# A change to a kernel

A Trainium2 kernel in raw Bass. Each change is traced through the code before it is run; then its result is given, and at the end why.

## The reference

~~~python
import numpy as np
import jax
import jax.numpy as jnp
def _softmax(x, axis=-1):
    return jax.nn.softmax(x, axis=axis)
def _gelu(x):
    return jax.nn.gelu(x, approximate=True)
def _silu(x):
    return jax.nn.silu(x)
def _sigmoid(x):
    return jax.nn.sigmoid(x)
def _layernorm(x, axis=-1, eps=1e-05):
    m = jnp.mean(x, axis=axis, keepdims=True)
    v = jnp.var(x, axis=axis, keepdims=True)
    return (x - m) / jnp.sqrt(v + eps)
def _scatter_add(tgt, idx, src, axis=0):
    return tgt.at[idx].add(src)
def _segment_sum(src, seg, n):
    return jax.ops.segment_sum(src, seg, n)
kernel_name = 'mk_rec_standalone_d1_rec_r8_76b491'
def setup_inputs(seed: int=0):
    np.random.seed(seed)
    _w = jnp.asarray
    def _rec_inputs():
        import jax
        import jax.numpy as jnp
        _rk = jax.random.key(seed)
        r_x = -9.80646e-05 + 1.00041 * jax.random.normal(jax.random.fold_in(_rk, 1), (512, 256), jnp.float32)
        return r_x
    r_x = _rec_inputs()
    def _L0_rec_setup():
        import jax, jax.numpy as jnp
        import numpy as np
        N_FEATURES = 256
        K_DIM = 16
        BATCH = 256
        key = jax.random.key(seed)
        k1, k2, k3 = jax.random.split(key, 3)
        x = jax.random.normal(k1, (BATCH, N_FEATURES), dtype=jnp.float32)
        w = jax.random.normal(k2, (N_FEATURES,), dtype=jnp.float32)
        v = jax.random.normal(k3, (N_FEATURES, K_DIM), dtype=jnp.float32)
        return {'x': x, 'w': w, 'v': v}
    _L0_rec_all = _L0_rec_setup()
    _L0_rec_in = {k: v for k, v in _L0_rec_all.items() if k in ('w', 'v')}
    del _L0_rec_all
    return {'r_x': r_x, 'L0_rec_w': _L0_rec_in['w'], 'L0_rec_v': _L0_rec_in['v']}
def reference(r_x, L0_rec_w, L0_rec_v):
    import jax
    import jax.numpy as jnp
    def _L0_rec_ref(x, w, v):
        import jax, jax.numpy as jnp
        import numpy as np
        N_FEATURES = 256
        K_DIM = 16
        BATCH = 256
        linear = w * x
        vv = v @ v.T
        inter = jnp.einsum('bi,bj,ij->bij', x, x, vv)
        B = x.shape[0]
        return jnp.concatenate([linear, inter.reshape(B, -1)], axis=1)
    y = _L0_rec_ref(r_x, L0_rec_w, L0_rec_v)
    return y
_drawn_inputs = setup_inputs
def setup_inputs(seed=0):
    import zlib
    import numpy as np
    out = dict(_drawn_inputs(seed))
    spreads = {}
    factors = {'L0_rec_w': 3.971}
    for name, (base, spread) in spreads.items():
        noise = np.random.default_rng([zlib.crc32(name.encode()), seed]).standard_normal(out[name].shape)
        drawn = base * np.exp(spread * noise) if base else spread * noise
        out[name] = jnp.asarray(drawn.astype(out[name].dtype))
    for name, factor in factors.items():
        out[name] = (out[name] * factor).astype(out[name].dtype)
    return out
~~~

## The kernel

This version passes the check below. Lines that stand in the diff are not repeated here, as marked.

~~~python
import concourse.bass as bass
from concourse import mybir
from contextlib import ExitStack
def pairwise_interactions(nc: bass.Bass, x: bass.AP, w: bass.AP, v: bass.AP, out: bass.AP):
    fp32 = mybir.dt.float32
    ALU = mybir.AluOpType
    ACT = mybir.ActivationFunctionType
    P = 128
    B, F = x.shape
    K = v.shape[1]
    H = F // P
    CHUNK = 32
    CHUNKS = B // CHUNK
# ... lines 14 to 20 stand in the diff
    HEAD_STEPS = FOUR + 1
    HEAD_EACH = FOUR // 2
    PER_HEAD = CHUNK // FOUR
    HEAD_BATCHES = HEADS * FOUR
# ... lines 25 to 46 stand in the diff
    linear_out = out[:, 0:F]
    inter_out = out[:, F:F + F * F]
    ctx = ExitStack()
    with ctx:
        def sb(name, shape, dt=fp32):
# ... lines 52 to 58 stand in the diff
        ident = sb("ident", [P, P])
        v_sb = sb("v_sb", [P, H, K])
        head_pick = sb("head_pick", [CHUNK, PER_HEAD, P])
        head_v = sb("head_v", [P, H, FOUR, PAD])
        head_vT = sb("head_vT", [P, F])
        zeros = sb("zeros", [P, P])
# ... lines 65 to 86 stand in the diff
            return o + 1 if n == 0 and o < 2 else HALVED + n * HEAD_EACH + o // 2 + 1
        def load_pair(engine, k, j):
# ... lines 89 to 98 stand in the diff
        v_loaded = sem("v_loaded")
# ... lines 100 to 106 stand in the diff
        head_pick_zeroed = sem("head_pick_zeroed")
        picks_zeroed = sem("picks_zeroed")
        tail_zeroed = sem("tail_zeroed")
        head_pick_ready = sem("head_pick_ready")
        pick_ready = sem("pick_ready")
        mask_step = sem("mask_step")
        mask_ready = sem("mask_ready")
        head_turned = sem("head_turned")
        head_vT_ready = sem("head_vT_ready")
# ... lines 116 to 122 stand in the diff
        spread = sem("spread")
        sides_ready = sem("sides_ready")
        made = sem("made")
        act_moved = sem("act_moved")
        dve_moved = sem("dve_moved")
        stored = [sem(f"stored{j}") for j in range(SLOTS)]
        early_stored = sem("early_stored")
        linear_made = sem("linear_made")
        linear_stored = sem("linear_stored")
        block = ctx.enter_context(nc.Block())
        @block.sync
        def _(sp):
# ... lines 135 to 143 stand in the diff
            for j in range(2):
                sp.wait_ge(act_moved, act_count(0, j))
                sp.wait_ge(dve_moved, dve_count(0, j))
                store_head(0, j, j + 1, early_stored)
            sp.wait_ge(act_moved, act_count(0, 2))
            store_head(0, 2, 3, early_stored)
            sp.wait_ge(dve_moved, dve_count(0, 3))
            store_head(0, 3, 4, stored[0])
            sp.wait_ge(act_moved, act_count(1, 0))
            sp.wait_ge(dve_moved, dve_count(1, 1))
            store_head(1, 0, 2, early_stored)
            sp.wait_ge(act_moved, act_count(1, 2))
            sp.wait_ge(dve_moved, dve_count(1, 3))
            store_head(1, 2, 4, stored[0])
# ... lines 158 to 178 stand in the diff
            pool.wait_ge(ident_zeroed, 1)
            pool.affine_select(out=ident[:, :], in_=ident[:, :], compare_op=ALU.not_equal, fill=1.0,
                               base=0, pattern=[[-1, P]], channel_multiplier=1).then_inc(ident_ready, 1)
            pool.memset(head_pick[:, 1, :], 0.0).then_inc(ident_zeroed, 1)
            pool.wait_ge(ident_zeroed, 2)
            for g0, g1 in ((1, 2), (2, PER_HEAD), (0, 1)):
                if g0 == 2:
                    pool.wait_ge(head_pick_zeroed, 2)
                    pool.wait_ge(v_repeated, 1)
                columns = head_pick[:, g0:g1, :].rearrange("p g (e k) -> p (g e) k", k=PAD)
# ... lines 189 to 200 stand in the diff
                               base=0, pattern=[[-1, CHUNK], [0, K]],
                               channel_multiplier=1).then_inc(pick_ready, 1)
            pool.wait_ge(picks_zeroed, 2)
            for h in range(TILES):
                rows = block_mask[h * TILE:(h + 1) * TILE, :]
                pool.affine_select(out=rows, in_=rows, compare_op=ALU.is_ge, fill=0.0, base=0,
                                   pattern=[[-K, BLOCK]], channel_multiplier=1).then_inc(mask_step, 1)
                pool.wait_ge(mask_step, h + 1)
                pool.affine_select(out=rows, in_=rows, compare_op=ALU.is_ge, fill=0.0, base=K - 1,
                                   pattern=[[K, BLOCK]], channel_multiplier=-1).then_inc(mask_ready, 1)
            pool.wait_ge(mask_ready, TILES)
            pool.wait_ge(w_loaded, DMA)
            pool.wait_ge(x_rows_loaded, DMA)
            pool.tensor_tensor(linear[:, :, :], x_rows[:, :, :],
# ... lines 215 to 229 stand in the diff
                for e in range(FOUR):
                    rows, t = slice(e * PAD, (e + 1) * PAD), e % H
                    mm = pe.matmul(FIRST_HALVES[e][:, 0, :], pair_sides[rows, 0, t::H], pair_sides[rows, 0, :],
                                   start=True, stop=True)
                    if t == H - 1:
                        mm.then_inc(made, 1)
            def make_second_pair():
                pe.wait_ge(pair_sides_ready, 2)
                for t in range(H):
                    for e in range(2):
                        rows = slice(e * PAD, (e + 1) * PAD)
                        mm = pe.matmul(FIRST_WHOLE[e][:, t, :], pair_sides[rows, 1, t::H], pair_sides[rows, 1, :],
                                       start=True, stop=True)
                        if t == H - 1:
                            mm.then_inc(made, 1)
            def head_group(n):
                if n == 1:
                    pe.wait_ge(head_vT_ready, 1)
                else:
                    pe.wait_ge(dve_moved, dve_count(n - 2, 1))
                if n < HEADS - 1:
                    if n == 1:
# ... lines 252 to 263 stand in the diff
                    for e in range(FOUR):
                        if t == 0:
                            if e == 0 and n >= 2:
                                pe.wait_ge(act_moved, act_count(n - 2, 2))
                            if e == 1 and n >= 2:
# ... lines 269 to 274 stand in the diff
                                pe.wait_ge(dve_moved, dve_count(0, 0))
                            if e == 3 and n == 1:
                                pe.wait_ge(act_moved, act_count(0, 1))
                            if e == 3 and n >= 2:
                                pe.wait_ge(act_moved, act_count(n - 1, 0))
                        rows = slice(e * PAD, (e + 1) * PAD)
                        mm = pe.matmul(head_bank(n, 1 + e)[:, t, :], sides[n % 2][rows, t::H], sides[n % 2][rows, :],
# ... lines 282 to 325 stand in the diff
            pe.wait_ge(ident_ready, 1)
            pe.wait_ge(v_repeated, 1)
            for h in range(H):
                tr = pe.transpose(HEAD_TURNED[:, 0, h * P:(h + 1) * P],
                                  head_v[:, h, :, :].rearrange("p e k -> p (e k)"), ident[:, :])
            tr.then_inc(head_turned, 1)
            pe.wait_ge(head_pick_ready, 1)
            pe.wait_ge(x_first_loaded, DMA)
            spread_head(1, FIRST_SPREAD[:, 0, :])
            make_first_pair()
            make_second_pair()
            for n in range(1, HEADS):
# ... lines 338 to 359 stand in the diff
                act.activation(head_out(0)[:, j, 0:F], FIRST_HALVES[2 * j][:, 0, :], ACT.Copy).then_inc(act_moved, 1)
            act.wait_ge(made, 3)
            act.activation(head_out(0)[:, 2, :], FIRST_WHOLE[0][:, :, :].rearrange("p t f -> p (t f)"),
                           ACT.Copy).then_inc(act_moved, 1)
            for n in range(1, HEADS):
                for e in (0, 2):
                    act.wait_ge(made, n * FOUR + (e + 1))
                    act.activation(head_out(n)[:, e, :], head_bank(n, 1 + e)[:, :, :].rearrange("p t f -> p (t f)"),
# ... lines 368 to 386 stand in the diff
            dve.memset(head_v[:, :, :, :], 0.0).then_inc(v_zeroed, 1)
            dve.memset(head_pick[:, 2:PER_HEAD, :], 0.0).then_inc(head_pick_zeroed, 1)
            dve.memset(head_pick[:, 0, :], 0.0).then_inc(head_pick_zeroed, 1)
            dve.wait_ge(v_zeroed, 1)
            dve.wait_ge(v_loaded, DMA)
            dve.tensor_copy(head_v[:, :, :, 0:K], v_sb[:, :, :].rearrange("p h (a k) -> p h a k", a=1)
                            .to_broadcast([P, H, FOUR, K])).then_inc(v_repeated, 1)
            dve.wait_ge(head_turned, 1)
            for k in range(PAIRS):
                dve.wait_ge(x_pair_loaded[k], 2 * DMA)
                rows = slice(0, P if k == 0 else 2 * PAD)
                dve.tensor_tensor(pair_sides[rows, k, :], HEAD_TURNED[rows, 0, :], x_pair[rows, k, :],
# ... lines 399 to 408 stand in the diff
            dve.tensor_tensor(sides[1][:, :], FIRST_SPREAD[:, 0, :], head_vT[:, :], ALU.mult).then_inc(head_sides_ready, 1)
            for j in range(2):
                dve.wait_ge(made, j + 1)
                dve.tensor_copy(head_out(0)[:, j, F:2 * F], FIRST_HALVES[2 * j + 1][:, 0, :]).then_inc(dve_moved, 1)
            dve.wait_ge(made, 4)
            dve.tensor_copy(head_out(0)[:, 3, :], FIRST_WHOLE[1][:, :, :].rearrange("p t f -> p (t f)")).then_inc(dve_moved, 1)
            for n in range(1, HEADS):
                if n >= 2:
                    dve.wait_ge(made, n * FOUR)
                if n < HEADS - 1:
                    dve.wait_ge(head_spread, n + 1)
                    dve.tensor_tensor(sides[(n + 1) % 2][:, :], head_bank(n, 0)[:, 0, :], head_vT[:, :],
# ... lines 421 to 449 stand in the diff
    import concourse.bacc as _bacc
    from concourse import mybir as _mybir
    from concourse.bass_utils import run_bass_kernel_spmd as _run
    nc = _bacc.Bacc("TRN2", target_bir_lowering=False, num_devices=1)
    arrays, args = {}, []
    for name in _INS:
        a = _np.ascontiguousarray(inputs[name])
        arrays[f"in_{name}_dram"] = a
        args.append(nc.dram_tensor(f"in_{name}_dram", a.shape, _mybir.dt.from_np(a.dtype), kind="ExternalInput").ap())
    b, f = inputs['r_x'].shape
    args.append(nc.dram_tensor("out_0_dram", (b, f + f * f), _mybir.dt.float32, kind="ExternalOutput").ap())
    pairwise_interactions(nc, *args)
    r = _run(nc, [arrays], core_ids=[0])
    return r.results[0]["out_0_dram"]
~~~

## The check

Each version is built for the chip and then run in the instruction-level simulator with its race detector on. The run must end, and the outputs must be finite and agree with the reference within bounds. A version can fail by a data race, a semaphore race, a deadlock, NaN or inf, wrong values, a read of memory that it has not written, or a refusal by the build. The simulator fills memory that was never written with NaN and refuses most reads of bytes that still belong to an earlier tile. The race detector takes semaphore waits and drains, with what follows from them, as order. Queue order serves between TensorE's matmuls and transposes, except in the row-tile case below; on another engine it does not order a compute instruction's write after an earlier compute instruction's read, whatever the distance. It also counts as data races, when nothing orders them, two engines on one PSUM bank and 32-partition quadrant, reads included; two matmuls from different row tiles of one tiling mode into one bank and quadrant; and two Pool instructions in which different Q7 cores both read or both write the same 16 partitions, the cores being counted from each operand's start partition. A wait on an engine's compute instruction covers its earlier compute instructions. Most reads of SBUF or PSUM bytes last written under another tensor's name are refused, padding included.

## Change 1, to the kernel above

~~~diff
--- before.py
+++ after.py
@@ -14,7 +14,7 @@
     ROWS = B // P
     BANKS = 8
     DMA = 16
-    SLOTS = 8
+    SLOTS = 4
     PAD = 32
     FOUR = P // PAD
     HEADS = 16
@@ -25,22 +25,25 @@
     PAIRS = FOUR // 2
     HALVED = 1
     TURN_AT = 5
+    SCALES_AT = (8, 10)
     LINEAR_AT = 12
     TILE = 64
     TILES = P // TILE
     BLOCK = TILE // K
-    GROUP = BLOCK * TILES
+    SET = BLOCK * TILES
+    SETS = 2
+    GROUP = SETS * SET
     GROUPS = (B - HEAD_BATCHES) // GROUP
     RUN = 8
     RUNS = F // RUN
-    PER_CHUNK = CHUNK // GROUP
-    LOOP = SLOTS
-    LOOPS = GROUPS // LOOP
-    OUTS = 8
-    MID = OUTS // 2
-    STEPS = OUTS + 1
-    BY_ACT = (0, 3, 4, 6, 7)
-    BY_DVE = (1, 2, 5)
+    STORES = SETS * TILES
+    ROUND = 4
+    ROUNDS = GROUPS // ROUND
+    WIDE = SETS * F
+    UNITS = RUN // 2
+    PAIR = 2
+    MID = 4
+    PLACES = UNITS * TILES + 1
     MADE = HEADS * FOUR
     MOVED = HALVED + HEADS * HEAD_EACH
     WARMING = 5
@@ -52,7 +55,8 @@
             return ctx.enter_context(nc.sbuf_tensor(name, shape, dt))
         def sem(name):
             return ctx.enter_context(nc.semaphore(name))
-        x_sb = sb("x_sb", [CHUNK, (CHUNKS + 1) * F])
+        x_head = sb("x_head", [CHUNK, HEAD_BATCHES // CHUNK, F])
+        x_sets = sb("x_sets", [CHUNK, (ROUNDS + 1) * WIDE])
         x_rows = sb("x_rows", [P, ROWS, F])
         w_rows = sb("w_rows", [P, F])
         linear = sb("linear", [P, ROWS, F])
@@ -65,22 +69,25 @@
         x_pair = sb("x_pair", [P, PAIRS, F])
         pair_sides = sb("pair_sides", [P, PAIRS, F])
         sides = [sb(f"sides{n}", [P, F]) for n in range(2)]
-        pick = sb("pick", [CHUNK, PER_CHUNK, P])
+        pick = sb("pick", [CHUNK, ROUND, P])
         block_mask = sb("block_mask", [P, BLOCK])
-        v_wide = sb("v_wide", [P, H, GROUP, K])
+        v_wide = sb("v_wide", [P, H, SET, K])
         vT = sb("vT", [P, F])
-        vT_blocks = sb("vT_blocks", [P, F, BLOCK])
-        moving = [sb(f"moving{n}", [P, F]) for n in range(2)]
-        fixed = [sb(f"fixed{n}", [P, RUN, RUNS, BLOCK]) for n in range(2)]
-        inter = sb("inter", [P, SLOTS, TILES, RUN * F])
-        bank = [ctx.enter_context(nc.psum_tensor(f"bank{n}", [P, H, F], fp32)) for n in range(BANKS)]
+        fixed = sb("fixed", [P, RUN, RUNS, BLOCK])
+        scales = sb("scales", [P, RUN, B // BLOCK])
+        moving = [sb(f"moving{n}", [P, SETS, F]) for n in range(2)]
+        inter = sb("inter", [P, SLOTS, SETS, TILES, RUN * F])
+        banks = ctx.enter_context(nc.psum_tensor("banks", [P, BANKS, H, F], fp32))
+        bank = [banks[:, n, :, :] for n in range(BANKS)]
         FIRST_SPREAD, FIRST_HALVES, FIRST_WHOLE, HEAD_TURNED = bank[0], bank[1:5], bank[5:7], bank[7]
         FIRST_STEPS = BANKS - 1
         def head_bank(n, pos):
             return bank[(FIRST_STEPS + HEAD_STEPS * (n - 1) + pos) % BANKS]
-        TURNED = head_bank(TURN_AT + 1, 2)
+        def turned_bank(n):
+            return head_bank(n + 1, 2)
         def head_out(n):
-            return inter[:, n // TILES, n % TILES, :].rearrange("p (e f) -> p e f", e=FOUR)
+            at = n % STORES
+            return inter[:, n // STORES, at // TILES, at % TILES, :].rearrange("p (e f) -> p e f", e=FOUR)
         def act_count(n, o):
             return o + 1 if n == 0 and o < 2 else HALVED + n * HEAD_EACH + o // 2 + 1
         def dve_count(n, o):
@@ -89,10 +96,18 @@
             rows = (H if k == 0 else 1) * PAD
             engine.dma_start(x_pair[j * rows:(j + 1) * rows, k, :],
                              x[2 * k + j:2 * k + j + 1, :].to_broadcast([rows, F])).then_inc(x_pair_loaded[k], DMA)
-        def place(o):
-            return o if o < MID else o + 1
-        def bank_at(i, pos):
-            return bank[(FIRST_STEPS + HEAD_STEPS * (HEADS - 1) + STEPS * i + pos) % BANKS]
+        def pair_at(i, place):
+            n = (1 + PLACES * i + place) % (BANKS // PAIR)
+            return banks[:, PAIR * n:PAIR * (n + 1), :, :]
+        def place_of(u, h):
+            return TILES * u + h + (1 if u >= UNITS // 2 else 0)
+        def act_units(m, u):
+            return MOVED + m * UNITS + u + 1
+        def dve_units(m, u):
+            return MOVED + m * UNITS + u + 1
+        def four(m, s, h):
+            n = (m // ROUND * SETS + s) * ROUND + m % ROUND
+            return (HEAD_BATCHES + n * SET) // BLOCK + h
         idle_zeroed = sem("idle_zeroed")
         v_zeroed = sem("v_zeroed")
         v_repeated = sem("v_repeated")
@@ -100,7 +115,8 @@
         w_loaded = sem("w_loaded")
         x_pair_loaded = [sem(f"x_pair_loaded{n}") for n in range(PAIRS)]
         x_first_loaded = sem("x_first_loaded")
-        x_loaded = sem("x_loaded")
+        x_head_loaded = sem("x_head_loaded")
+        x_sets_loaded = sem("x_sets_loaded")
         x_rows_loaded = sem("x_rows_loaded")
         ident_zeroed = sem("ident_zeroed")
         ident_ready = sem("ident_ready")
@@ -116,7 +132,9 @@
         v_wide_ready = sem("v_wide_ready")
         turned = sem("turned")
         vT_ready = sem("vT_ready")
-        blocks_ready = sem("blocks_ready")
+        fixed_ready = sem("fixed_ready")
+        scales_turned = sem("scales_turned")
+        scales_ready = sem("scales_ready")
         head_spread = sem("head_spread")
         pair_sides_ready = sem("pair_sides_ready")
         head_sides_ready = sem("head_sides_ready")
@@ -135,9 +153,10 @@
             sp.dma_start(v_sb[:, :, :], v.rearrange("(h p) k -> p h k", p=P)).then_inc(v_loaded, DMA)
             load_pair(sp, 0, 1)
             load_pair(sp, 1, 1)
-            sp.dma_start(x_sb[:, F:CHUNKS * F].rearrange("p (c f) -> p c f", f=F),
-                         x[CHUNK:B, :].rearrange("(c p) f -> p c f", p=CHUNK)).then_inc(x_loaded, DMA)
+            sp.dma_start(x_head[:, 1, :], x[CHUNK:HEAD_BATCHES, :]).then_inc(x_head_loaded, DMA)
             sp.dma_start(x_rows[:, :, :], x.rearrange("(p c) f -> p c f", c=ROWS)).then_inc(x_rows_loaded, DMA)
+            sp.dma_start(x_sets[:, 0:ROUNDS * WIDE].rearrange("p (n f) -> p n f", f=F),
+                         x[HEAD_BATCHES:B, :].rearrange("(n p) f -> p n f", p=CHUNK)).then_inc(x_sets_loaded, DMA)
             def store_head(n, e0, e1, done):
                 rows = inter_out[n * FOUR + e0:n * FOUR + e1, :]
                 sp.dma_start(rows.rearrange("b (p f) -> p b f", p=P), head_out(n)[:, e0:e1, :]).then_inc(done, DMA)
@@ -158,21 +177,24 @@
             for n in range(2, HEADS):
                 sp.wait_ge(act_moved, act_count(n, 2))
                 sp.wait_ge(dve_moved, dve_count(n, 3))
-                store_head(n, 0, FOUR, stored[n // TILES])
+                store_head(n, 0, FOUR, stored[n // STORES])
                 if n == LINEAR_AT:
                     sp.wait_ge(linear_made, 1)
                     sp.dma_start(linear_out.rearrange("(p c) f -> p c f", c=ROWS), linear[:, :, :]).then_inc(linear_stored, DMA)
             for m in range(GROUPS):
                 for h in range(TILES):
-                    sp.wait_ge(act_moved, MOVED + m * len(BY_ACT) + (4, 5)[h])
-                    sp.wait_ge(dve_moved, MOVED + m * len(BY_DVE) + (2, 3)[h])
-                    b = HEAD_BATCHES + m * GROUP + h * BLOCK
-                    sp.dma_start(inter_out[b:b + BLOCK, :].rearrange("b (q f) -> q b f", q=RUNS),
-                                 inter[:, m % SLOTS, h, :]).then_inc(stored[m % SLOTS], DMA)
+                    if h == 0:
+                        sp.wait_ge(dve_moved, dve_units(m, UNITS - 1))
+                    else:
+                        sp.wait_ge(act_moved, act_units(m, UNITS - 1))
+                    for s in range(SETS):
+                        b = four(m, s, h) * BLOCK
+                        sp.dma_start(inter_out[b:b + BLOCK, :].rearrange("b (q f) -> q b f", q=RUNS),
+                                     inter[:, m % SLOTS, s, h, :]).then_inc(stored[m % SLOTS], DMA)
             sp.wait_ge(linear_stored, DMA)
             sp.wait_ge(early_stored, 4 * DMA)
             for i in range(SLOTS):
-                sp.wait_ge(stored[i], TILES * DMA * (LOOPS + 1))
+                sp.wait_ge(stored[i], STORES * DMA * (ROUNDS + 1))
         @block.gpsimd
         def _(pool):
             pool.memset(ident[:, :], 0.0).then_inc(ident_zeroed, 1)
@@ -189,12 +211,12 @@
                 pool.affine_select(out=columns, in_=columns, compare_op=ALU.not_equal, fill=1.0, base=-FOUR * g0,
                                    pattern=[[-1, (g1 - g0) * FOUR], [0, PAD]],
                                    channel_multiplier=1).then_inc(head_pick_ready, 1)
-            pool.memset(x_sb[:, CHUNKS * F:], 0.0).then_inc(tail_zeroed, 1)
+            pool.memset(x_sets[:, ROUNDS * WIDE:], 0.0).then_inc(tail_zeroed, 1)
             pool.memset(pick[:, :, :], 0.0).then_inc(picks_zeroed, 1)
             pool.memset(block_mask[:, :], 1.0).then_inc(picks_zeroed, 1)
             pool.wait_ge(v_loaded, DMA)
             pool.tensor_copy(v_wide[:, :, :, :], v_sb[:, :, :].rearrange("p h (a k) -> p h a k", a=1)
-                             .to_broadcast([P, H, GROUP, K])).then_inc(v_wide_ready, 1)
+                             .to_broadcast([P, H, SET, K])).then_inc(v_wide_ready, 1)
             pool.wait_ge(picks_zeroed, 1)
             columns = pick[:, :, :].rearrange("p g (e k) -> p (g e) k", k=K)
             pool.affine_select(out=columns, in_=columns, compare_op=ALU.not_equal, fill=1.0,
@@ -215,15 +237,16 @@
                                w_rows[:, :].rearrange("p (a f) -> p a f", a=1).to_broadcast([P, ROWS, F]),
                                ALU.mult).then_inc(linear_made, 1)
             pool.wait_ge(vT_ready, 1)
-            pool.tensor_tensor(vT_blocks[:, :, :],
-                               vT[:, :].rearrange("p (f a) -> p f a", a=1).to_broadcast([P, F, BLOCK]),
-                               block_mask[:, :].rearrange("p (a c) -> p a c", a=1).to_broadcast([P, F, BLOCK]),
-                               ALU.mult).then_inc(blocks_ready, 1)
+            pool.tensor_tensor(fixed[:, :, :, :],
+                               vT[:, :].rearrange("p (q t a) -> p t q a", t=RUN, a=1).to_broadcast([P, RUN, RUNS, BLOCK]),
+                               block_mask[:, :].rearrange("p (a b c) -> p a b c", a=1, b=1)
+                               .to_broadcast([P, RUN, RUNS, BLOCK]),
+                               ALU.mult).then_inc(fixed_ready, 1)
         @block.tensor
         def _(pe):
             def spread_head(n, to):
                 c = n // PER_HEAD
-                pe.matmul(to, head_pick[:, n % PER_HEAD, :], x_sb[:, c * F:(c + 1) * F],
+                pe.matmul(to, head_pick[:, n % PER_HEAD, :], x_head[:, c, :],
                           start=True, stop=True).then_inc(head_spread, 1)
             def make_first_pair():
                 pe.wait_ge(pair_sides_ready, 1)
@@ -252,12 +275,12 @@
                         pe.wait_ge(head_pick_ready, 2)
                     if n == PER_HEAD - 1:
                         pe.wait_ge(head_pick_ready, 3)
-                        pe.wait_ge(x_loaded, DMA)
+                        pe.wait_ge(x_head_loaded, DMA)
                     spread_head(n + 1, head_bank(n, 0)[:, 0, :])
                 else:
                     pe.wait_ge(pick_ready, 1)
-                    pe.matmul(head_bank(n, 0)[:, 0, :], pick[:, 0, :],
-                              x_sb[:, HEAD_BATCHES // CHUNK * F:(HEAD_BATCHES // CHUNK + 1) * F],
+                    pe.wait_ge(x_sets_loaded, DMA)
+                    pe.matmul(head_bank(n, 0).rearrange("p s f -> p (s f)"), pick[:, 0, :], x_sets[:, 0:WIDE],
                               start=True, stop=True).then_inc(spread, 1)
                 pe.wait_ge(head_sides_ready, n)
                 for t in range(H):
@@ -269,6 +292,8 @@
                                 pe.wait_ge(dve_moved, dve_count(n - 2, 3))
                             if e == 1 and n == TURN_AT + 1:
                                 pe.wait_ge(vT_ready, 1)
+                            if e == 1 and n - 1 in SCALES_AT:
+                                pe.wait_ge(scales_ready, SCALES_AT.index(n - 1) + 1)
                             if e == 1 and n == 1:
                                 pe.wait_ge(act_moved, act_count(0, 0))
                             if e == 2 and n == 1:
@@ -282,44 +307,45 @@
                                        start=True, stop=True)
                         if t == H - 1:
                             mm.then_inc(made, 1)
-            def wait_bank(r, i, pos):
-                before = STEPS * i + pos - BANKS
-                m, at = r * LOOP + before // STEPS, before % STEPS
-                if at == MID:
-                    pe.wait_ge(sides_ready, m + 2)
-                    return
-                o = at if at < MID else at - 1
-                more = 1 if before < 0 and o in (MID, MID + 2) else 0
-                if o in BY_ACT:
-                    pe.wait_ge(act_moved, MOVED + m * len(BY_ACT) + BY_ACT.index(o) + 1 + more)
-                else:
-                    pe.wait_ge(dve_moved, MOVED + m * len(BY_DVE) + BY_DVE.index(o) + 1)
             def spread_next(r, i):
-                g = (i + 1) % PER_CHUNK
-                c = HEAD_BATCHES // CHUNK + r * (LOOP // PER_CHUNK) + (i + 1) // PER_CHUNK
-                pe.matmul(bank_at(i, MID)[:, 0, :], pick[:, g, :], x_sb[:, bass.ds(c * F, F)],
+                pe.matmul(pair_at(i, MID)[:, 0, :, :].rearrange("p s f -> p (s f)"), pick[:, (i + 1) % ROUND, :],
+                          x_sets[:, bass.ds((r + (i + 1) // ROUND) * WIDE, WIDE)],
                           start=True, stop=True).then_inc(spread, 1)
-            def make_outputs(r, i, two):
-                for t in (0, 1):
-                    for h in range(TILES):
-                        pos = place(TILES * two + h)
-                        if two == 1 and t == 1 and h == TILES - 1:
-                            wait_bank(r, i, MID)
-                        if t == 0:
-                            wait_bank(r, i, pos)
-                        rows = slice(h * TILE, (h + 1) * TILE)
-                        mm = pe.matmul(bank_at(i, pos)[:, t, :],
-                                       fixed[i % 2][rows, 2 * two + t, :, :].rearrange("p q c -> p (q c)"),
-                                       moving[i % 2][rows, :], start=True, stop=True)
-                        if t == 1:
-                            mm.then_inc(made, 1)
+            def make_step(i, u, n, h):
+                rows = slice(h * TILE, (h + 1) * TILE)
+                mm = pe.matmul(pair_at(i, place_of(u, h))[:, n, :, :].rearrange("p s f -> p (s f)"),
+                               fixed[rows, PAIR * u + n, :, :].rearrange("p q c -> p (q c)"),
+                               moving[i % 2][rows, :, :].rearrange("p s f -> p (s f)"), start=True, stop=True)
+                if n == PAIR - 1:
+                    mm.then_inc(made, 1)
             def make_group(r, i):
-                pe.wait_ge(sides_ready, r * LOOP + i + 1)
-                make_outputs(r, i, 0)
-                make_outputs(r, i, 1)
+                m = r * ROUND + i
+                pe.wait_ge(dve_moved, dve_units(m - 1, 2))
+                make_step(i, 0, 0, 0)
+                pe.wait_ge(act_moved, act_units(m - 1, 2))
+                make_step(i, 0, 0, 1)
+                make_step(i, 0, 1, 0)
+                make_step(i, 0, 1, 1)
+                pe.wait_ge(dve_moved, dve_units(m - 1, 3))
+                make_step(i, 1, 0, 0)
+                pe.wait_ge(act_moved, act_units(m - 1, 3))
+                make_step(i, 1, 0, 1)
+                make_step(i, 1, 1, 0)
+                make_step(i, 1, 1, 1)
+                pe.wait_ge(dve_moved, dve_units(m, 0))
                 spread_next(r, i)
-                make_outputs(r, i, 2)
-                make_outputs(r, i, 3)
+                pe.wait_ge(act_moved, act_units(m, 0))
+                make_step(i, 2, 0, 0)
+                pe.wait_ge(dve_moved, dve_units(m, 1))
+                make_step(i, 2, 0, 1)
+                make_step(i, 2, 1, 0)
+                make_step(i, 2, 1, 1)
+                pe.wait_ge(act_moved, act_units(m, 1))
+                make_step(i, 3, 0, 0)
+                pe.wait_ge(sides_ready, m + 2)
+                make_step(i, 3, 0, 1)
+                make_step(i, 3, 1, 0)
+                make_step(i, 3, 1, 1)
             pe.wait_ge(idle_zeroed, 1)
             for n in range(WARMING):
                 pe.matmul(FIRST_WHOLE[1][:, 0, 0:P], zeros[:, :], zeros[:, :], start=True, stop=True)
@@ -338,22 +364,32 @@
                 head_group(n)
                 if n == TURN_AT:
                     pe.wait_ge(v_wide_ready, 1)
-                    pe.wait_ge(dve_moved, dve_count(TURN_AT - 1, 3))
+                    pe.wait_ge(dve_moved, dve_count(n - 1, 3))
                     for h in range(H):
-                        tr = pe.transpose(TURNED[:, 0, h * P:(h + 1) * P],
+                        tr = pe.transpose(turned_bank(n)[:, 0, h * P:(h + 1) * P],
                                           v_wide[:, h, :, :].rearrange("p e k -> p (e k)"), ident[:, :])
                     tr.then_inc(turned, 1)
+                if n in SCALES_AT:
+                    pe.wait_ge(x_rows_loaded, DMA)
+                    pe.wait_ge(dve_moved, dve_count(n - 1, 3))
+                    for k in range(RUN // 2):
+                        t = SCALES_AT.index(n) * (RUN // 2) + k
+                        tr = pe.transpose(turned_bank(n).rearrange("p h (a b) -> p (h a) b", b=P)[:, k, :],
+                                          x_rows[:, :, t::RUN].rearrange("p c q -> p q c"), ident[:, :])
+                    tr.then_inc(scales_turned, 1)
             pe.wait_ge(act_moved, act_count(HEADS - 2, 2))
             pe.wait_ge(dve_moved, dve_count(HEADS - 2, 3))
             pe.wait_ge(tail_zeroed, 1)
-            with pe.Fori(0, LOOPS) as r:
-                for i in range(LOOP):
+            pe.wait_ge(sides_ready, 1)
+            pe.wait_ge(fixed_ready, 1)
+            with pe.Fori(0, ROUNDS) as r:
+                for i in range(ROUND):
                     make_group(r, i)
         @block.scalar
         def _(act):
             load_pair(act, 0, 0)
             load_pair(act, 1, 0)
-            act.dma_start(x_sb[:, 0:F], x[0:CHUNK, :]).then_inc(x_first_loaded, DMA)
+            act.dma_start(x_head[:, 0, :], x[0:CHUNK, :]).then_inc(x_first_loaded, DMA)
             act.dma_start(w_rows[:, :], w.rearrange("(a f) -> a f", a=1).to_broadcast([P, F])).then_inc(w_loaded, DMA)
             for j in range(2):
                 act.wait_ge(made, j + 1)
@@ -368,19 +404,25 @@
                                    ACT.Copy).then_inc(act_moved, 1)
                 if n == TURN_AT:
                     act.wait_ge(turned, 1)
-                    act.activation(vT[:, :], TURNED[:, 0, :], ACT.Copy).then_inc(vT_ready, 1)
+                    act.activation(vT[:, :], turned_bank(n)[:, 0, :], ACT.Copy).then_inc(vT_ready, 1)
+                if n in SCALES_AT:
+                    k = SCALES_AT.index(n)
+                    act.wait_ge(scales_turned, k + 1)
+                    act.activation(scales[:, k * (RUN // 2):(k + 1) * (RUN // 2), :].rearrange("p t g -> p (t g)"),
+                                   turned_bank(n).rearrange("p h f -> p (h f)"), ACT.Copy).then_inc(scales_ready, 1)
             act.wait_ge(early_stored, 4 * DMA)
-            def move_group(r, i):
-                act.wait_ge(stored[i], (r + 1) * (TILES * DMA))
-                for o in BY_ACT:
-                    act.wait_ge(made, MADE + (r * LOOP + i) * OUTS + (o + 1))
-                    h, two = o % TILES, o // TILES
-                    act.activation(inter[:, i, h, two * 2 * F:(two + 1) * 2 * F],
-                                   bank_at(i, place(o))[:, :, :].rearrange("p t f -> p (t f)"),
-                                   ACT.Copy).then_inc(act_moved, 1)
-            with act.Fori(0, LOOPS) as r:
-                for i in range(LOOP):
-                    move_group(r, i)
+            act.wait_ge(scales_ready, len(SCALES_AT))
+            for m in range(GROUPS):
+                act.wait_ge(stored[m % SLOTS], (m // SLOTS + 1) * (STORES * DMA))
+                for u in range(UNITS):
+                    act.wait_ge(made, MADE + (m * UNITS + u) * TILES + 2)
+                    for n in range(PAIR):
+                        t = PAIR * u + n
+                        for s in range(SETS):
+                            move = act.activation(inter[:, m % SLOTS, s, 1, t * F:(t + 1) * F],
+                                                  pair_at(m % ROUND, place_of(u, 1))[:, n, s, :], ACT.Copy,
+                                                  scale=scales[:, t, four(m, s, 1):four(m, s, 1) + 1])
+                    move.then_inc(act_moved, 1)
         @block.vector
         def _(dve):
             dve.memset(zeros[:, :], 0.0).then_inc(idle_zeroed, 1)
@@ -399,10 +441,8 @@
                                   ALU.mult).then_inc(pair_sides_ready, 1)
             dve.tensor_copy(head_vT[:, :], HEAD_TURNED[:, 0, :]).then_inc(head_vT_ready, 1)
             def make_sides(spread_x, n):
-                dve.tensor_tensor(moving[n][:, :], spread_x, vT[:, :], ALU.mult)
-                dve.tensor_tensor(fixed[n][:, :, :, :].rearrange("p t q c -> p q t c"),
-                                  spread_x.rearrange("p (q t a) -> p q t a", t=RUN, a=1).to_broadcast([P, RUNS, RUN, BLOCK]),
-                                  vT_blocks[:, :, :].rearrange("p (q t) c -> p q t c", t=RUN),
+                dve.tensor_tensor(moving[n][:, :, :], spread_x,
+                                  vT[:, :].rearrange("p (a f) -> p a f", a=1).to_broadcast([P, SETS, F]),
                                   ALU.mult).then_inc(sides_ready, 1)
             dve.wait_ge(head_vT_ready, 1)
             dve.wait_ge(head_spread, 1)
@@ -421,29 +461,28 @@
                                       ALU.mult).then_inc(head_sides_ready, 1)
                 else:
                     dve.wait_ge(vT_ready, 1)
-                    dve.wait_ge(blocks_ready, 1)
                     dve.wait_ge(spread, 1)
-                    make_sides(head_bank(n, 0)[:, 0, :], 0)
+                    make_sides(head_bank(n, 0), 0)
                 for e in (1, 3):
                     dve.wait_ge(made, n * FOUR + (e + 1))
                     dve.tensor_copy(head_out(n)[:, e, :],
                                     head_bank(n, 1 + e)[:, :, :].rearrange("p t f -> p (t f)")).then_inc(dve_moved, 1)
             dve.wait_ge(early_stored, 4 * DMA)
-            def move_group(r, i):
-                m = r * LOOP + i
-                dve.wait_ge(stored[i], (r + 1) * (TILES * DMA))
-                for o in BY_DVE:
-                    if o == 5:
+            dve.wait_ge(scales_ready, len(SCALES_AT))
+            for m in range(GROUPS):
+                dve.wait_ge(stored[m % SLOTS], (m // SLOTS + 1) * (STORES * DMA))
+                for u in range(UNITS):
+                    if u == UNITS // 2:
                         dve.wait_ge(spread, m + 2)
-                        dve.wait_ge(made, MADE + m * OUTS)
-                        make_sides(bank_at(i, MID)[:, 0, :], (i + 1) % 2)
-                    dve.wait_ge(made, MADE + m * OUTS + (o + 1))
-                    h, two = o % TILES, o // TILES
-                    dve.tensor_copy(inter[:, i, h, two * 2 * F:(two + 1) * 2 * F],
-                                    bank_at(i, place(o))[:, :, :].rearrange("p t f -> p (t f)")).then_inc(dve_moved, 1)
-            with dve.Fori(0, LOOPS) as r:
-                for i in range(LOOP):
-                    move_group(r, i)
+                        make_sides(pair_at(m % ROUND, MID)[:, 0, :, :], (m + 1) % 2)
+                    dve.wait_ge(made, MADE + (m * UNITS + u) * TILES + 1)
+                    t, g, step = PAIR * u, four(m, 0, 0), four(m, 1, 0) - four(m, 0, 0)
+                    dve.tensor_tensor(inter[:, m % SLOTS, :, 0, t * F:(t + PAIR) * F]
+                                      .rearrange("p s (t f) -> p t s f", t=PAIR),
+                                      pair_at(m % ROUND, place_of(u, 0)),
+                                      scales[:, t:t + PAIR, g:g + step + 1:step]
+                                      .rearrange("p t (s a) -> p t s a", a=1).to_broadcast([P, PAIR, SETS, F]),
+                                      ALU.mult).then_inc(dve_moved, 1)
 _INS = ['r_x', 'L0_rec_w', 'L0_rec_v']
 def kernel(**inputs):
     import numpy as _np
~~~

### Trace

1. Hunks in order.
   - Constants: SLOTS 8→4, SET=8, SETS=2, GROUP=16, GROUPS=28, ROUND=4, ROUNDS=7, WIDE=512, UNITS=4, STORES=4, PLACES=9, MOVED=33, MADE=64.
   - Buffers: `x_sb` splits into `x_head` and `x_sets`. `vT_blocks` goes. `fixed` becomes one static buffer, `scales` is new, `moving` is twice as wide, and one PSUM tensor `banks` holds all eight banks.
   - Helpers: `pair_at`, `place_of`, `act_units`, `dve_units`, `four`.
   - Semaphores: `x_head_loaded`, `x_sets_loaded`, `fixed_ready`, `scales_turned`, `scales_ready`.
   - SP: loads and stores. Pool: the tail memset and `fixed`. PE: the spread, the scale transposes and the group schedule. ACT and DVE: scaled evacuations, unrolled in Python.

2. Space. `inter` is 4·2·2·2048·4 = 131072 bytes, as before (8·2·2048·4). `x_sets` is 8·512·4 = 16 KiB; `fixed`, `scales` and `moving` are 4 KiB each. `vT_blocks` and one `fixed` leave. The named buffers come to about 185 KiB, against about 208. `banks` is 8·2·256·4 = 16384 bytes, all of PSUM.

3. Loads. `x_head[:, 1, :]` receives rows 32..63. `spread_head(8, ...)` is its first reader, at n=7, behind `pe.wait_ge(x_head_loaded, DMA)`. Half 0 is behind `x_first_loaded`. `x_sets[:, 0:3584]` takes 14 chunks of rows 64..511. Columns 3584..4095 are the tail, zeroed under `tail_zeroed`. The last spread (r=6, i=3) reads 7·512..8·512, exactly the tail. PE waits for `x_sets_loaded` in head 15 and for `tail_zeroed` before the loop. Nothing unwritten is read.

4. Does the batch mapping agree? `pick[:, g, :]` puts chunk row 8g+e on partitions 16e..16e+15. Group m=4r+i, set s therefore holds batch 64+32(2r+s)+8i+e. `four` gives n=(2r+s)·4+i and block (64+8n)/4+h, which is the same batch. Values: m=0 gives blocks 16 and 17 for s=0, and 24 and 25 for s=1; m=27, s=1, h=1 gives 16+110+1=127, the last one.

5. Values. `fixed[(h,c,k), t, q, c]` is vT at feature 8q+t masked to block c, and `moving` is x_j·vT_j. The matmul gives vv_ij·x_j on partition 4q+c and lacks x_i. The transpose input `x_rows[:, :, t::RUN]`, viewed as p q c, holds x[4p+c, 8q+t], so its transpose has x[4g+c, 8q+t] on partition 4q+c, column g. That is the missing factor. `scales` rows 0..3 come from n=8 and rows 4..7 from n=10, each as four 128-column pieces filling one bank.

6. Are the scale transposes safe in PSUM? `turned_bank(8)` is `head_bank(9, 2)`, position 49, bank 1. Its earlier user is position 41, head 7's e=3, read by DVE; `pe.wait_ge(dve_moved, dve_count(n - 1, 3))` is exactly that. The next writer is head 9's e=1, behind `scales_ready` ≥ 1. For n=10, position 59 follows 51, head 9's e=3, and head 11 waits for 2. No partial sum is open there; the Trainium skill's PSUM page describes packed transposes in one bank as fine because nothing accumulates. ACT waits for `scales_turned` k+1, incremented on the last transpose.

7. Is the transpose operand legal? Its free dimensions are [32 step 8, 4 step 256], which cannot merge, while the output is flat 128. It has 128 elements and starts at partition 0 with an ordinary partition step, in fp32 like `ident` and the output. The hardware form takes two free dimensions. Whether the builder compares shapes rather than counts is not printed, so a little risk remains.

8. Fixed on Pool: three free dimensions each of [8, 32, 4], SBUF only, all from partition 0. It waits for `vT_ready`, and Pool already waited for `mask_ready` ≥ 2. PE waits for `fixed_ready` before the loop. DVE's lost `blocks_ready` wait went with the read it guarded.

9. Entry into the loop. Head 14 uses banks 0,1,2,3,4 and head 15 uses 5,6,7,0,1. At m=0, place 0 is pair 1 (banks 2,3), freed by `act_count(14, 2)` and `dve_count(14, 3)`, both waited for. Place 1 is banks 4,5; bank 5 held the spread and is freed by `sides_ready` ≥ 1. Place 2 is banks 6,7: `dve_units(-1, 2)`=32 is head 15's e=1, and `act_units(-1, 2)`=32 is e=0. Place 3 is banks 0,1, with both counts at 33. The negative m is only arithmetic, and the old waits also formed r·LOOP−1.

10. Steady group. Place 4 (spread) follows place 0, wait `dve_units(m, 0)`. Place 5 follows 1, ACT (m,0). Place 6 follows 2, DVE (m,1). Place 7 follows 3, ACT (m,1). Place 8 follows the spread, `sides_ready` ≥ m+2. In the next group, places 0..3 follow 5, 6, 7 and 8, with waits DVE 2, ACT 2, DVE 3, ACT 3 of m−1. From i=3 to i=0 the index goes 28 to 37, pair 0 to pair 1, so `m % ROUND` names the same pairs in each round. Every change of row tile in a bank has a reader's wait between, so TensorE queue order is not relied on there.

11. Counters. Heads give 3+15·2=33 moves per engine, so `MOVED` is right. Within a unit, the h=0, n=1 matmul increments `made` first, then h=1. DVE waits for +1 and ACT for +2, and both banks of the pair are written by then. ACT's increment stands on its fourth activation and covers the earlier three. For m=27 the last ACT wait is 64+111·2+2=288, the total made.

12. Could `moving` be overwritten early, now that the separate `made` wait is gone? DVE writes `moving[(m + 1) % 2]` after `spread` ≥ m+2, a matmul that follows every read by group m−1, and it has also waited for unit 1 of group m. Group m+1 reads only after `sides_ready` ≥ m+2. Both directions hold.

13. DVE operand shapes: output [2,2,256] with steps 256, 4096, 1; PSUM input contiguous over two banks, t by s by f; scales slice g:g+9:8, two entries, with g at most 118. One PSUM input only. ACT takes `scale` as a [128,1] SBUF pointer, which its page allows. Both engines wait for `scales_ready` ≥ 2.

14. Stores. Early stores total 4. Each `stored[j]` gets 64 from the heads (slot 0: e=3 of head 0, half of head 1, heads 2 and 3) and 64 per group. Group m waits for (m//4+1)·64. Stores of h=0 can follow DVE alone, yet DVE first waited for the full 64, so no later increment can stand in for an earlier one in ACT's wait. The end value is 64·8=512.

15. Deadlock? Units 0 and 1 need only m−1. DVE unit 0 releases the spread, the spread releases `make_sides`, and that needs only DVE units 0 and 1. ACT needs `made` and `stored`, and the stores of m−4 need only the moves of m−4. No cycle appears.

16. Weighing. No fault was found. The riskiest new access is place 8 overwriting the spread's bank, closed by `pe.wait_ge(sides_ready, m + 2)`. What remains is builder acceptance of the unmerged transpose operand. The forecast is a pass.

Verdict before the run: it passes the check (chance of passing: 86 in 100).

### Result

The version was refused by the build.

~~~text
AssertionError: matmul: the stationary operand (lhsT) lowers to [[1024, 128], [8, 32], [256, 4]], which must be a [K, M] pattern with exactly one free dimension (got 3 dims including the partition dim); slice or rearrange lhsT so its free dims merge (the compiler back end: "RHS AP can only have one free dimension")
  line 500, in kernel: pairwise_interactions(nc, *args)
  line 245, in pairwise_interactions: @block.tensor
  line 377, in _: tr = pe.transpose(turned_bank(n).rearrange("p h (a b) -> p (h a) b", b=P)[:, k, :],
~~~

## Trying a fix

Step 7 left this open. `x_rows[:, :, t::RUN]` in q, c order is the message's `[8, 32], [256, 4]`: 4·256 is not 8, so the two free dims cannot merge. `lhsT` may have one. A repair must store x as q, c, t, so that `t::RUN` alone yields column 4q+c; a Pool copy leaves stores and scales unchanged.

~~~diff
--- before.py
+++ after.py
@@ -76,4 +76,5 @@
         fixed = sb("fixed", [P, RUN, RUNS, BLOCK])
         scales = sb("scales", [P, RUN, B // BLOCK])
+        x_runs = sb("x_runs", [P, ROWS * F])
         moving = [sb(f"moving{n}", [P, SETS, F]) for n in range(2)]
         inter = sb("inter", [P, SLOTS, SETS, TILES, RUN * F])
@@ -134,4 +135,5 @@
         vT_ready = sem("vT_ready")
         fixed_ready = sem("fixed_ready")
+        x_runs_ready = sem("x_runs_ready")
         scales_turned = sem("scales_turned")
         scales_ready = sem("scales_ready")
@@ -234,4 +236,6 @@
             pool.wait_ge(w_loaded, DMA)
             pool.wait_ge(x_rows_loaded, DMA)
+            pool.tensor_copy(x_runs[:, :].rearrange("p (q c t) -> p q c t", c=ROWS, t=RUN),
+                             x_rows[:, :, :].rearrange("p c (q t) -> p q c t", t=RUN)).then_inc(x_runs_ready, 1)
             pool.tensor_tensor(linear[:, :, :], x_rows[:, :, :],
                                w_rows[:, :].rearrange("p (a f) -> p a f", a=1).to_broadcast([P, ROWS, F]),
@@ -371,10 +375,10 @@
                     tr.then_inc(turned, 1)
                 if n in SCALES_AT:
-                    pe.wait_ge(x_rows_loaded, DMA)
+                    pe.wait_ge(x_runs_ready, 1)
                     pe.wait_ge(dve_moved, dve_count(n - 1, 3))
                     for k in range(RUN // 2):
                         t = SCALES_AT.index(n) * (RUN // 2) + k
                         tr = pe.transpose(turned_bank(n).rearrange("p h (a b) -> p (h a) b", b=P)[:, k, :],
-                                          x_rows[:, :, t::RUN].rearrange("p c q -> p q c"), ident[:, :])
+                                          x_runs[:, t::RUN], ident[:, :])
                     tr.then_inc(scales_turned, 1)
             pe.wait_ge(act_moved, act_count(HEADS - 2, 2))
~~~

Each row of `x_runs` holds 1024 values, so `t::RUN` gives one free dim, [8, 128], with x[4p+c, 8q+t] at column 4q+c. `x_runs_ready` orders the Pool copy before PE, and Pool reaches it without needing head 8. The buffer adds 4 KiB to about 185. The copy has three free dims on each side. The main risk is a later fault, in the loop or the scaled moves, that the refusal hid. Chance of passing: 85 in 100.

The patched version passed the check.

The run confirms that the build takes the stationary operand `x_runs[:, t::RUN]` and that the version as a whole passes, simulated only and not run on a chip. The patch cures the fault and keeps `scales` and the stores as the change laid them out. It gives up 4 KiB per partition and puts one more Pool copy before the `linear` product and the first scale transpose. No other printed stationary operand needs mending. The order q, c, t is not the only one that serves, as the text before the run had it: with x stored as t, q, c, each t would be one contiguous run of 128 values, which is also a single free dim.

## Why change 1 failed

The message itself states the deciding rule: the stationary operand must be a [K, M] pattern with exactly one free dimension. Two free dims merge only if the outer step equals the inner step times the inner count. Before the change, `x_rows` was read by Pool's `linear` product and by no printed TensorE instruction, and the printed transposes read operands folded by `rearrange("p e k -> p (e k)")`, so no stationary operand broke the rule.

On a chip. The build refuses this version, so no program exists and nothing reaches a chip.

The trace in hindsight. Step 7 went wrong. It derived the right pattern, "[32 step 8, 4 step 256], which cannot merge", and then asserted "The hardware form takes two free dimensions". Nothing printed supported that for a stationary operand. It then asked whether the builder compares shapes or counts, which was not the question. Step 16 kept the same place only as leftover risk and named another access as the riskiest.

The printed code gave a contrast. The other transposes feed `v_wide[:, h, :, :].rearrange("p e k -> p (e k)")` and `head_v[:, h, :, :].rearrange("p e k -> p (e k)")`, both folded to one free dim. The new operand alone was permuted and left unfolded. That was a reason to doubt it, and the message settles the rule.

The bank positions, the move counts, the block indices and the store totals were recounted and agree, and the patched version passed with them unchanged.

To carry over. When a change feeds a permuted, strided view to a matmul or transpose as the stationary operand, write out its step and count pairs and check that the free dims merge into exactly one (outer step = inner step × inner count). If they do not, slice or rearrange the operand so that they do; where no view gives the needed column order, reorder the data before TensorE reads it.
